# A change to a kernel

A Trainium2 kernel in Tile for eight cores. Each change is traced through the code before it is run; then its result is given, and at the end why.

## The inputs

From the reference program:

~~~python
kernel_name = 'mk_prb_d1_jaxref_r8_327a07'
_drawn_inputs = setup_float32
def setup_float32(seed: int=0):
    np.random.seed(seed)
    _w = jnp.asarray
    def _L0_attn_setup():
        import jax, jax.numpy as jnp
        import numpy as np
        D = 128
        K_LOW1 = D // 4
        K_LOW2 = D // 4
        def mix_precision_matmul(x, w):
            d = x.shape[-1]
            w1 = w[:K_LOW1]
            wh = w[K_LOW1:d - K_LOW2]
            w2 = w[d - K_LOW2:]
            y1 = jnp.matmul(x[..., :K_LOW1].astype(jnp.float16), w1.astype(jnp.float16)).astype(jnp.float32)
            yh = jnp.matmul(x[..., K_LOW1:d - K_LOW2], wh)
            y2 = jnp.matmul(x[..., d - K_LOW2:].astype(jnp.float16), w2.astype(jnp.float16)).astype(jnp.float32)
            return y1 + yh + y2
        key = jax.random.key(0)
        k1, k2, k3, k4 = jax.random.split(key, 4)
        B, N, d = (8, 256, D)
        x = jax.random.normal(k1, (B, N, d), dtype=jnp.float32)
        weight_qkv = jax.random.normal(k2, (d, 3 * d), dtype=jnp.float32) * d ** (-0.5)
        out_w = jax.random.normal(k3, (d, d), dtype=jnp.float32) * d ** (-0.5)
        out_b = jax.random.normal(k4, (d,), dtype=jnp.float32) * 0.01
        return {'x': x, 'weight_qkv': weight_qkv, 'out_w': out_w, 'out_b': out_b}
    _L0_attn_in = _L0_attn_setup()
    def _L0_ffn_setup():
        import jax, jax.numpy as jnp
        import numpy as np
        B, T = (2, 256)
        D_MODEL, D_HIDDEN = (128, 256)
        N_EXPERTS, TOP_K = (8, 2)
        N_TOKENS = B * T
        CAPACITY = 2 * N_TOKENS * TOP_K // N_EXPERTS
        key = jax.random.key(0)
        k_x, k_rw, k_w, k_v, k_o = jax.random.split(key, 5)
        x = jax.random.normal(k_x, (B, T, D_MODEL), jnp.float32)
        router_w = jax.random.normal(k_rw, (N_EXPERTS, D_MODEL), jnp.float32) * D_MODEL ** (-0.5)
        router_b = jnp.zeros((N_EXPERTS,), jnp.float32)
        W = jax.random.normal(k_w, (N_EXPERTS, D_MODEL, D_HIDDEN), jnp.float32) * D_MODEL ** (-0.5)
        V = jax.random.normal(k_v, (N_EXPERTS, D_MODEL, D_HIDDEN), jnp.float32) * D_MODEL ** (-0.5)
        W_out = jax.random.normal(k_o, (N_EXPERTS, D_HIDDEN, D_MODEL), jnp.float32) * D_HIDDEN ** (-0.5)
        return {'x': x, 'router_w': router_w, 'router_b': router_b, 'W': W, 'V': V, 'W_out': W_out}
    _L0_ffn_in = _L0_ffn_setup()
    _d = {'L0_attn_x': _L0_attn_in['x'], 'L0_attn_weight_qkv': _L0_attn_in['weight_qkv'], 'L0_attn_out_w': _L0_attn_in['out_w'], 'L0_attn_out_b': _L0_attn_in['out_b'], 'L0_ffn_router_w': _L0_ffn_in['router_w'], 'L0_ffn_router_b': _L0_ffn_in['router_b'], 'L0_ffn_W': _L0_ffn_in['W'], 'L0_ffn_V': _L0_ffn_in['V'], 'L0_ffn_W_out': _L0_ffn_in['W_out']}
    _x0 = _d['L0_attn_x']
    _d['L0_attn_x'] = jax.random.normal(jax.random.fold_in(jax.random.key(0), 1), (4, 1024, 128), dtype=_x0.dtype)
    del _x0
    return _d
def setup_float32(seed=0):
    import zlib
    import numpy as np
    out = dict(_drawn_inputs(seed))
    spreads = {'L0_ffn_router_b': (0.0, 0.1)}
    factors = {'L0_attn_out_b': 5.679}
    for name, (base, spread) in spreads.items():
        noise = np.random.default_rng([zlib.crc32(name.encode()), seed]).standard_normal(out[name].shape)
        drawn = base * np.exp(spread * noise) if base else spread * noise
        out[name] = jnp.asarray(drawn.astype(out[name].dtype))
    for name, factor in factors.items():
        out[name] = (out[name] * factor).astype(out[name].dtype)
    return out
def setup_inputs():
    return {k: jnp.asarray(v).astype(jnp.bfloat16) for k, v in setup_float32(0).items()}
~~~

## The kernel

This version passes the check below.

~~~python
from contextlib import ExitStack
from concourse import mybir
import concourse.bass as bass
A = mybir.AluOpType
AF = mybir.ActivationFunctionType
X = mybir.AxisListType.X
ET = mybir.EngineType
BF = mybir.dt.bfloat16
F32 = mybir.dt.float32
I32 = mybir.dt.int32
I16 = mybir.dt.int16
U16 = mybir.dt.uint16
ALL = [list(range(8))]
def input_shard_spec():
    e = ("core_a", "core_b", "hbm")
    return {
        "L0_attn_x": (("core_a", "core_b"), None, None),
        "L0_ffn_W": (e, None, None),
        "L0_ffn_V": (e, None, None),
        "L0_ffn_W_out": (e, None, None),
    }
def kernel(tc, ins, outs):
    nc = tc.nc
    xf = ins["L0_attn_x"].rearrange("b t d -> (b t) d")
    out = outs[0].rearrange("b t d -> (b t) d")
    xd = nc.dram_tensor("xn_rows", [4096, 144], I16)
    nc.scalar.preload_act_table_set("natural_log_exp_and_others")
    with tc.manual_schedule(engines={ET.PE, ET.Activation, ET.DVE, ET.Pool}), tc.sbuf_pool(name="sb", bufs=1) as sb, tc.psum_pool(name="ps", bufs=1) as ps, ExitStack() as stack:
        def S(shape, dtype=BF, name=None, **k):
            return sb.tile(shape, dtype, name=name, **k)
        def P(shape, dtype, name, tag, bufs):
            return ps.tile(shape, dtype, name=name, tag=tag, bufs=bufs)
        MTp = S([128, 192], name="MTp")
        MT = MTp[:, 32:64]
        MR = S([128, 8, 16], F32, name="MR")
        TL = S([128, 8, 2], F32, name="TL")
        YAs = [S([128, 8, 128], name=f"YA{h}") for h in range(2)]
        every = S([128, 8, 4, 128], name="every")
        nc.vector.memset(MTp[:], 0.0)
        cc = stack.enter_context(
            tc.collective(
                replica_groups=ALL,
                shared_outs=[MT, MR[:], TL[:], YAs[0][:], YAs[1][:], every[:], xd[:, :]],
                sems=13,
            )
        )
        sems = iter(list(cc.sems))
        def send(dst, src, acquire, **kw):
            recv = next(sems)
            inc = cc.remote_dma_broadcast_einops(dst, src, remote_sem=recv, **kw)
            cc.wait_inc(recv, inc, acquire=[acquire])
        x_sb = S([128, 8, 128], name="x_sb")
        xv = xf[:, :].rearrange("(j p) d -> p j d", p=128)
        nc.sync.dma_start(out=x_sb[:], in_=xv)
        rw_sb = S([128, 128], name="rw_sb")
        rb_bc = S([128, 8], name="rb_bc")
        wqkv = S([128, 384], name="wqkv")
        ow = S([128, 128], name="ow")
        w_e = S([128, 2, 256], name="w_e")
        wo_e = S([128, 2, 128], name="wo_e")
        nc.vector.memset(rw_sb[:], 0.0)
        nc.scalar.dma_start(out=rw_sb[0:8, :], in_=ins["L0_ffn_router_w"][:, :])
        nc.scalar.dma_start(out=rb_bc[:], in_=ins["L0_ffn_router_b"][:].partition_broadcast(128))
        nc.scalar.dma_start(out=wqkv[:], in_=ins["L0_attn_weight_qkv"][:, :])
        nc.scalar.dma_start(out=ow[:], in_=ins["L0_attn_out_w"][:, :])
        pid = nc.sync.partition_id()
        x_q = S([128, 4, 128], name="x_q")
        nc.sync.dma_start(out=w_e[:, 0, :], in_=ins["L0_ffn_W"][0, :, :])
        nc.sync.dma_start(out=w_e[:, 1, :], in_=ins["L0_ffn_V"][0, :, :])
        nc.sync.dma_start(out=wo_e[:], in_=ins["L0_ffn_W_out"][0, :, :].rearrange("(h p) d -> p h d", p=128))
        nc.sync.dma_start(out=x_q[:], in_=xf[bass.ds((pid % 2) * 512, 512), :].rearrange("(p i) d -> p i d", i=4))
        Wvo = S([128, 128], name="Wvo")
        nc.sync.dma_start(out=Wvo[127:128, :], in_=ins["L0_attn_out_b"][:].unsqueeze(0))
        def half(t, off, j):
            return t[:, bass.ds(off, 4), :][:, j, :]
        def xo(off, j):
            return half(x_sb, off, j)
        def xs(off, j):
            return half(x_sb, off, j)
        ident = S([128, 128], name="ident")
        U = S([128, 128], name="U")
        SL = S([128, 128], name="SL")
        ones = S([128, 128], name="ones")
        nc.vector.memset(ones[:], 1.0)
        eps = S([128, 1], F32, name="eps")
        nc.vector.memset(eps[:], 1e-5)
        xnT = S([128, 8, 128], name="xnT")
        nc.vector.memset(xnT[:].bitcast(I32), 0x3F803F80)
        NM = S([128, 4, 128], name="NM")
        nc.vector.memset(NM[:], 0.0)
        p_t = nc.tensor.partition_id()
        o_t = nc.tensor.snap((p_t % 2) * 4)
        p_v = nc.vector.partition_id()
        o_v = nc.vector.snap((p_v % 2) * 4)
        h_v = nc.vector.snap(4 - (p_v % 2) * 4)
        s_v = nc.vector.snap((p_v // 2) * 2 + (1 - p_v % 2))
        p_a = nc.scalar.partition_id()
        o_a = nc.scalar.snap((p_a % 2) * 4)
        nc.gpsimd.affine_select(
            out=ident[:], in_=ones[:], compare_op=A.is_equal, fill=0.0, base=0, pattern=[[-1, 128]], channel_multiplier=1
        )
        last = S([128, 128], name="last")
        nc.gpsimd.affine_select(
            out=last[:], in_=ones[:], compare_op=A.is_equal, fill=0.0, base=-127, pattern=[[0, 128]], channel_multiplier=1
        )
        Rm = S([128, 128], name="Rm")
        nc.vector.tensor_tensor(Rm[:], ident[:], last[:], A.subtract)
        it32 = S([128, 2, 2], I32, name="it32")
        itf = S([128, 1], F32, name="itf")
        nc.gpsimd.iota(it32[:, 0, :], pattern=[[0, 2]], base=0, channel_multiplier=1)
        p_g = nc.gpsimd.partition_id()
        o_g = nc.gpsimd.snap((p_g % 2) * 4)
        h_g = nc.gpsimd.snap(4 - (p_g % 2) * 4)
        s_g = nc.gpsimd.snap((p_g // 2) * 2 + (1 - p_g % 2))
        io8 = S([128, 2, 8, 4], U16, name="io8")
        nc.gpsimd.iota(io8[:], pattern=[[0, 2], [1, 8], [0, 4]], base=0, channel_multiplier=0)
        CS = S([128, 128], name="CS")
        nc.gpsimd.memset(CS[:, 0:1], 0.0)
        nc.gpsimd.memset(CS[:, 32:128], 4.0)
        nc.gpsimd.affine_select(
            out=U[:], in_=ones[:], compare_op=A.is_ge, fill=0.0, base=0, pattern=[[1, 128]], channel_multiplier=-1
        )
        nc.gpsimd.affine_select(
            out=SL[:], in_=ones[:], compare_op=A.is_gt, fill=0.0, base=0, pattern=[[-1, 128]], channel_multiplier=1
        )
        io256 = S([128, 256], BF, name="io256")
        nc.gpsimd.iota(io256[:], pattern=[[1, 256]], base=0, channel_multiplier=0, allow_small_or_imprecise_dtypes=True)
        iop = S([128, 2], F32, name="iop")
        nc.gpsimd.iota(iop[:], pattern=[[128, 2]], base=0, channel_multiplier=1, allow_small_or_imprecise_dtypes=True)
        shift = S([128, 8], F32, name="shift")
        nc.gpsimd.iota(shift[:], pattern=[[-512, 8]], base=-3328, channel_multiplier=0, allow_small_or_imprecise_dtypes=True)
        Dsb = S([128, 130], name="Dsb")
        nc.gpsimd.memset(Dsb[:, 129:130], 128.0)
        Vs = S([128, 8, 132], name="Vs")
        nc.gpsimd.memset(Vs[:, :, 128:129], 1.0)
        xg = S([128, 2, 144], I16, name="xg")
        nc.gpsimd.memset(xg[:], 0.0)
        ioq = S([128, 4, 128], BF, name="ioq")
        nc.gpsimd.iota(
            ioq[:], pattern=[[1, 4], [4, 128]], base=-256, channel_multiplier=0, allow_small_or_imprecise_dtypes=True
        )
        nc.vector.tensor_scalar(it32[:, 1, 0:1], it32[:, 0, 0:1], 3, None, A.bitwise_and)
        nc.vector.tensor_scalar(itf[:], it32[:, 1, 0:1], 0.0, None, A.is_equal)
        nc.vector.tensor_scalar(Dsb[:, 128:129], itf[:], -3968.0, 1024.0, A.mult, A.add)
        def warm(n, tag="s", bufs=2):
            w_ps = P([128, 4, 128], F32, f"warm{len(warms)}", tag, bufs)
            warms.append(w_ps)
            for _ in range(n):
                nc.tensor.matmul(
                    w_ps[:], lhsT=ones[:], rhs=ones[:].unsqueeze(1).to_broadcast([128, 4, 128]), start=True, stop=True
                )
        warms = []
        warm(4)
        MR0 = S([128, 8, 16], F32, name="MR0")
        nc.vector.memset(MR0[:], 0.0)
        regs = S([128, 4], F32, name="regs")
        nc.vector.tensor_copy(regs[:, 0:1], half(xnT, h_v, 0)[:, 0:1])
        nc.vector.tensor_copy(regs[:, 1:2], MR0[:, bass.ds(s_v, 1), :].rearrange("p a b -> p (a b)")[:, 0:1])
        st = S([128, 4, 6], F32, name="st")
        mr = S([128, 4, 4], F32, name="mr")
        lnv = S([128, 4], F32, name="lnv")
        nmean = S([128, 4], F32, name="nmean")
        for j in range(4):
            nc.vector.bn_stats(st[:, j, :], xo(o_v, j))
        for j in range(4):
            nc.vector.bn_aggr(mr[:, j, 0:2], st[:, j, :])
        xt_ps = P([128, 4, 128], BF, "xt_ps", "st", 2)
        for j in range(4):
            nc.tensor.transpose(xt_ps[:, j, :], xo(o_t, j), ident[:])
        xT = S([128, 4, 128], name="xT")
        nc.scalar.copy(xT[:], xt_ps[:])
        rwt_ps = P([128, 128], BF, "rwt_ps", "pv", 1)
        nc.tensor.transpose(rwt_ps[:], rw_sb[:], ident[:])
        warm(2)
        rwT = S([128, 8], name="rwT")
        nc.scalar.copy(rwT[:], rwt_ps[:, 0:8])
        nc.scalar.activation(lnv[:], mr[:, :, 1], AF.Ln, bias=eps[:, 0:1])
        nc.scalar.activation(mr[:, :, 2], lnv[:], AF.Exp, scale=-0.5)
        nc.scalar.preload_act_table_set("exp_and_others")
        nc.vector.tensor_scalar(nmean[:], mr[:, :, 0], -1.0, None, A.mult)
        nc.gpsimd.tensor_tensor(mr[:, :, 3], nmean[:], mr[:, :, 2], A.mult)
        send(MR[:], mr[:].rearrange("p j k -> p (j k)"), MR[:], repeat="R p f -> S p R f")
        sw_ps = P([128, 8], F32, "sw_ps", "s", 2)
        nc.tensor.matmul(sw_ps[:], lhsT=ones[:], rhs=rwT[:], start=True, stop=True)
        lg_ps = P([128, 4, 8], F32, "lg_ps", "m", 1)
        for j in range(4):
            nc.tensor.matmul(lg_ps[:, j, :], lhsT=xT[:, j, :], rhs=rwT[:], start=True, stop=True)
        t0 = S([128, 4, 8], F32, name="t0")
        dl = S([128, 4, 8], F32, name="dl")
        nc.vector.tensor_tensor(
            t0[:], sw_ps[:].unsqueeze(1).to_broadcast([128, 4, 8]), mr[:, :, 0].unsqueeze(2).to_broadcast([128, 4, 8]), A.mult
        )
        nc.vector.tensor_tensor(dl[:], lg_ps[:, 0:4, :], t0[:], A.subtract)
        xr = S([128, 4, 144], I16, name="xr")
        mx = S([128, 4, 8], F32, name="mx")
        mi = S([128, 4, 8], U16, name="mi")
        def lg(j):
            return xr[:, j, 128:144].bitcast(F32)
        def xn(j):
            return xr[:, j, 0:128].bitcast(BF)
        nc.vector.tensor_tensor(dl[:], dl[:], mr[:, :, 2].unsqueeze(2).to_broadcast([128, 4, 8]), A.mult)
        nc.vector.tensor_tensor(
            xr[:, :, 128:144].bitcast(F32), dl[:], rb_bc[:].unsqueeze(1).to_broadcast([128, 4, 8]), A.add
        )
        for j in range(4):
            nc.vector.max(mx[:, j, :], lg(j))
        for j in range(4):
            nc.vector.max_index(mi[:, j, :], mx[:, j, :], lg(j))
        eq = S([128, 2, 8, 4], name="eq")
        nc.vector.tensor_tensor(
            eq[:].rearrange("p k e j -> p e k j"),
            io8[:].rearrange("p k e j -> p e k j"),
            mi[:, :, 0:2].rearrange("p j k -> p k j").unsqueeze(1).to_broadcast([128, 8, 2, 4]),
            A.is_equal,
        )
        mask = S([128, 8, 4], name="mask")
        nc.vector.tensor_tensor(mask[:], eq[:, 0, :, :], eq[:, 1, :, :], A.add)
        xdv = xd[:, :].rearrange("(j r p) d -> j r p d", j=4, r=8)
        def send_row(j):
            dst = xdv[j].rearrange("r p d -> p r d")
            send(dst, xr[:, j, :], dst, repeat="R p f -> S p R f")
        xsn = S([128, 4, 128], name="xsn")
        def sibling(eng, j, off, core):
            m = MR[:, bass.ds(core, 1), :].rearrange("p a b -> p (a b)")[:, 4 * j + 2 : 4 * j + 4]
            eng.tensor_scalar(xsn[:, j, :], xs(off, j), m[:, 0:1], m[:, 1:2], A.mult, A.add)
        for j in (0, 3):
            nc.gpsimd.tensor_scalar(xn(j), xo(o_g, j), mr[:, j, 2:3], mr[:, j, 3:4], A.mult, A.add)
        send_row(0)
        sibling(nc.gpsimd, 2, h_g, s_g)
        send(MT, mask[:].rearrange("p e j -> p (e j)"), MT, rearrange="R p (S j) -> S p (R j)")
        wt_ps = P([128, 4, 128], F32, "wt_ps", "st", 2)
        for k in range(3):
            nc.tensor.matmul(wt_ps[:, k, :], lhsT=wqkv[:, 128 * k : 128 * k + 128], rhs=Rm[:], start=True, stop=True)
        nc.tensor.matmul(wt_ps[:, 3, :], lhsT=ow[:], rhs=ident[:], start=True, stop=True)
        warm(2)
        wT = S([128, 4, 128], name="wT")
        nc.scalar.copy(wT[:], wt_ps[:])
        for j in range(1, 3):
            nc.scalar.activation(xn(j), xo(o_a, j), AF.Identity, bias=mr[:, j, 3:4], scale=mr[:, j, 2:3])
        for j in range(1, 4):
            send_row(j)
        fold_ps = P([128, 2, 128], F32, "fold_ps", "pv", 1)
        nc.tensor.matmul(fold_ps[:, 0, :], lhsT=wT[:, 0, :], rhs=wT[:, 1, :], start=True, stop=True)
        nc.tensor.matmul(fold_ps[:, 1, :], lhsT=wT[:, 2, :], rhs=wT[:, 3, :], start=True, stop=True)
        warm(3)
        Aw = S([128, 128], name="Aw")
        nc.scalar.mul(Aw[:], fold_ps[:, 0, :], 128.0 ** -0.5)
        nc.scalar.copy(Wvo[0:127, :], fold_ps[0:127, 1, :])
        xno_ps = P([128, 4, 128], BF, "xno_ps", "st", 2)
        for j in range(4):
            nc.tensor.transpose(xno_ps[:, j, :], xn(j), ident[:])
        nc.scalar.copy(xnT[0:127, 0:4, :], xno_ps[0:127, :, :])
        qT = S([128, 4, 128], name="qT")
        for j in (0, 1, 3):
            sibling(nc.vector, j, h_v, s_v)
        xns_ps = P([128, 4, 128], BF, "xns_ps", "st", 2)
        for j in range(4):
            nc.tensor.transpose(xns_ps[:, j, :], xsn[:, j, :], ident[:])
        nc.vector.tensor_tensor_scan(CS[:, 1:32], ones[:, 0:31], MT[:, 0:31], 0.0, A.mult, A.add)
        ops = P([128, 1], F32, "ops", "pv", 1)
        rps = P([128, 128], F32, "rps", "m", 1)
        nc.tensor.matmul(ops[:], lhsT=CS[:], rhs=ones[:, 0:1], start=True, stop=True)
        nc.tensor.matmul(rps[:, 0:128], lhsT=MTp[:, 32:160], rhs=U[:], start=True, stop=False)
        nc.tensor.matmul(rps[:, 0:128], lhsT=MTp[:, 31:159], rhs=SL[:], start=False, stop=True)
        G = S([128, 256], name="G")
        nc.vector.tensor_scalar(G[:], io256[:], ops[:, 0:1], None, A.is_ge)
        nc.vector.tensor_copy(xnT[0:127, 4:8, :], xns_ps[0:127, :, :])
        nc.scalar.copy(Dsb[:, 0:128], rps[:, 0:128])
        tin = S([128, 2], F32, name="tin")
        rowi = S([128, 2], I32, name="rowi")
        junk = S([128, 2, 128], name="junk")
        tl = S([128, 8, 2], F32, name="tl")
        q_ps = P([128, 512], F32, "q_ps", "s", 2)
        nc.tensor.matmul(q_ps[:], lhsT=Aw[:], rhs=xnT[:, 0:4, :].rearrange("p j t -> p (j t)"), start=True, stop=True)
        qv = q_ps[:].rearrange("p (t i) -> p i t", i=4)
        nc.scalar.copy(qT[:, 0, :], qv[:, 0, :])
        nc.scalar.copy(qT[:, 1:4, :], qv[:, 1:4, :])
        def slots():
            cps = [P([128, 130], F32, f"cps{h}", ("pv", "m")[h], 1) for h in range(2)]
            for h in range(2):
                nc.tensor.matmul(cps[h][:], lhsT=G[:, 128 * h : 128 * h + 128], rhs=Dsb[:], start=True, stop=True)
            for h in range(2):
                nc.vector.tensor_scalar(
                    junk[:, h, :], cps[h][:, 0:128], iop[:, h : h + 1], 2944.0, A.is_le, A.add, accum_out=tin[:, h : h + 1]
                )
                nc.vector.tensor_tensor(rowi[:, h : h + 1], tin[:, h : h + 1], cps[h][:, 128:129], A.add)
                nc.gpsimd.indirect_dma_start(
                    out=xg[:, h, :],
                    out_offset=None,
                    in_=xd[:, :],
                    in_offset=bass.IndirectOffsetOnAxis(ap=rowi[:, h : h + 1], axis=0),
                    bounds_check=4095,
                    oob_is_err=False,
                )
            cpss.extend(cps)
        cpss = []
        tb = S([128, 2], F32, name="tb")
        def tcopy():
            for h in range(2):
                nc.scalar.copy(tb[:, h : h + 1], cpss[h][:, 129:130])
        def toks():
            for h in range(2):
                nc.vector.scalar_tensor_tensor(
                    tl[:, :, h], tb[:, h : h + 1].to_broadcast([128, 8]), tin[:, h : h + 1], shift[:], A.add, A.add
                )
            send(TL[:].rearrange("p r j -> p (r j)"), tl[:].rearrange("p e j -> p (e j)"), TL[:], rearrange="R p (S j) -> S p (R j)")
        Soh = S([128, 8, 2, 512], name="Soh")
        ioqf = ioq[:].rearrange("p i t -> p (i t)")
        def onehot(eng, e, h):
            eng.tensor_scalar(Soh[:, e, h, :], ioqf, TL[:, e, h : h + 1], None, A.is_equal)
        sqs = {}
        def square(e, h):
            sqs[e, h] = S([128, 512], name=f"sq{e}{h}")
            nc.scalar.activation(sqs[e, h][:], ioqf, AF.Square, scale=-1.0, bias=TL[:, e, h : h + 1])
        def onehot_act(e, h):
            nc.scalar.activation(Soh[:, e, h, :], sqs[e, h][:], AF.Relu, scale=-1.0, bias=1.0)
        def values(g):
            v_ps = P([128, 4, 128], F32, f"v_ps{g}", "st", 2)
            for j in range(4):
                nc.tensor.matmul(v_ps[:, j, :], lhsT=xnT[:, 4 * g + j, :], rhs=Wvo[:], start=True, stop=True)
            nc.scalar.copy(Vs[:, 4 * g : 4 * g + 4, 0:128], v_ps[:])
        att = S([128, 4, 128], F32, name="att")
        rinv = S([128, 4], F32, name="rinv")
        sps, qms, PTs, pvs = {}, {}, {}, {}
        mms = []
        def scores(i, now=True):
            s_ps = P([128, 1024], F32, f"s_ps{i}", "s", 2)
            for g in range(2):
                nc.tensor.matmul(
                    s_ps[:, 512 * g : 512 * g + 512],
                    lhsT=qT[:, i, :],
                    rhs=xnT[:, 4 * g : 4 * g + 4, :].rearrange("p j t -> p (j t)"),
                    start=True,
                    stop=True,
                )
            sps[i] = s_ps
            if now:
                rowmax(i)
        def rowmax(i):
            nc.vector.tensor_reduce(NM[:, i, 127:128], sps[i][:], axis=X, op=A.max, negate=True)
        def scores_only(i):
            scores(i, False)
        def qm(i):
            q = P([128, 128], F32, f"qm_ps{i}", "m", 1)[:] if i < 3 else mms[1][:, 128:256]
            nc.tensor.matmul(q, lhsT=ident[:], rhs=qT[:, i, :], start=True, stop=False)
            nc.tensor.matmul(q, lhsT=NM[:, i, :], rhs=ident[:], start=False, stop=True)
            qms[i] = S([128, 128], name=f"qm{i}")
            nc.scalar.copy(qms[i][:], q)
        sts = {}
        def pm(i, g):
            st_ps = sts[i, g] = P([128, 4, 128], F32, f"st_ps{i}{g}", "st", 2)
            for j in range(4):
                nc.tensor.matmul(st_ps[:, j, :], lhsT=xnT[:, 4 * g + j, :], rhs=qms[i][:], start=True, stop=True)
        def px(i, g):
            if g == 0:
                PTs[i] = S([128, 8, 128], name=f"PT{i}", tag="PT", bufs=4)
            nc.scalar.activation(PTs[i][:, 4 * g : 4 * g + 4, :], sts[i, g][:], AF.Exp)
        def pv(i):
            pvs[i] = P([128, 129], F32, f"pv_ps{i}", "m" if i % 2 else "pv", 1)
            for j in range(8):
                nc.tensor.matmul(pvs[i][:], lhsT=PTs[i][:, j, :], rhs=Vs[:, j, 0:129], start=(j == 0), stop=(j == 7))
        def recip(i):
            nc.vector.reciprocal(rinv[:, i : i + 1], pvs[i][:, 128:129])
        def attm(i):
            nc.scalar.mul(att[:, i, :], pvs[i][:, 0:128], rinv[:, i : i + 1])
        def attg(i):
            nc.gpsimd.tensor_scalar(att[:, i, :], pvs[i][:, 0:128], rinv[:, i : i + 1], None, A.mult)
        def xadd(i):
            nc.gpsimd.tensor_tensor(att[:, i, :], att[:, i, :], x_q[:, i, :], A.add)
        Ys = [S([128, 128], name=f"Y{h}") for h in range(2)]
        exs, xgTs, hTs, ths = {}, {}, {}, {}
        gmx = S([128, 2, 8], F32, name="gmx")
        gs = S([128, 4, 2], F32, name="gs")
        def ex_tr(h):
            if h == 0:
                exs[0] = P([128, 512], F32, "ex0", "pv", 1)
                exs[1] = P([128, 1024], F32, "ex1", "s", 2)
            xgt_ps = exs[1][:, 512 + 64 * h : 576 + 64 * h].bitcast(BF)
            nc.tensor.transpose(xgt_ps, xg[:, h, 0:128].bitcast(BF), ident[:])
            xgTs[h] = S([128, 128], name=f"xgT{h}")
            nc.scalar.copy(xgTs[h][:], xgt_ps)
        def ex_ab(h):
            for k in (1, 0):
                for c in range(2):
                    nc.tensor.matmul(
                        exs[h][:, 256 * k + 128 * c : 256 * k + 128 * c + 128],
                        lhsT=w_e[:, k, 128 * c : 128 * c + 128],
                        rhs=xgTs[h][:],
                        start=True,
                        stop=True,
                    )
        def gm(h):
            nc.vector.max(gmx[:, h, :], xg[:, h, 128:144].bitcast(F32))
        def gz():
            nc.vector.tensor_tensor(gs[:, 0, :], gmx[:, :, 0], gmx[:, :, 1], A.add)
            le = xg[:, :, 128:144].bitcast(F32)[:, :, bass.ds(p_v, 1)].rearrange("p h a -> p (h a)")
            nc.vector.scalar_tensor_tensor(gs[:, 1, :], gs[:, 0, :], -0.5, le, A.mult, A.add)
        def tz():
            nc.scalar.activation(gs[:, 2, :], gs[:, 1, :], AF.Tanh)
        def wz():
            nc.vector.tensor_scalar(gs[:, 3, :], gs[:, 2, :], 0.5, 0.5, A.mult, A.add)
        def ex_t(h):
            ths[h] = S([128, 256], F32, name=f"th{h}")
            nc.scalar.activation(ths[h][:], exs[h][:, 256:512], AF.Tanh, scale=0.5)
        def ex_h(h):
            gb = S([128, 256], F32, name=f"gb{h}")
            nc.vector.scalar_tensor_tensor(gb[:], ths[h][:], 1.0, exs[h][:, 256:512], A.add, A.mult)
            hTs[h] = S([128, 2, 128], name=f"hT{h}")
            nc.vector.scalar_tensor_tensor(
                hTs[h][:].rearrange("p c s -> p (c s)"), gb[:], 0.5, exs[h][:, 0:256], A.mult, A.mult
            )
        def ex_y(h):
            y_ps = exs[1][:, 640:768] if h else P([128, 128], F32, "y_ps", "m", 1)[:]
            for c in range(2):
                nc.tensor.matmul(y_ps, lhsT=hTs[h][:, c, :], rhs=wo_e[:, c, :], start=(c == 0), stop=(c == 1))
            nc.scalar.mul(Ys[h][:], y_ps, gs[:, 3, h : h + 1])
            send(YAs[h][:], Ys[h][:], YAs[h][:], repeat="R p f -> S p R f")
        mps = []
        def base_tiles():
            mm = [P([128, 1024], F32, f"m_ps{k}", "s", 2) for k in range(2)]
            mms.extend(mm)
            mps.extend(mm[1 - i % 2][:, 512 * (i // 2) : 512 * (i // 2) + 128] for i in range(4))
        def comb(i, h, es):
            for e in es:
                nc.tensor.matmul(
                    mps[i],
                    lhsT=Soh[:, e, h, 128 * i : 128 * i + 128],
                    rhs=YAs[h][:, e, :],
                    start=(h == 0 and e == es[0]),
                    stop=(h == 1 and e == es[-1]),
                )
        def comb0(i):
            comb(i, 0, (0, 1, 2, 4, 3, 5, 6, 7))
        def comb1(i):
            comb(i, 1, (1, 2, 3, 4, 5, 6, 7, 0))
        res = S([128, 4, 128], name="res")
        outr = out.rearrange("(r p i) d -> p r i d", r=8, i=4)
        def finish(i):
            nc.vector.tensor_tensor(res[:, i, :], mps[i], att[:, i, :], A.add)
            send(every[:, :, i, :], res[:, i, :], every[:, :, i, :], repeat="R p f -> S p R f")
            if i % 2:
                nc.sync.dma_start(out=outr[:, :, i - 1 : i + 1, :], in_=every[:, :, i - 1 : i + 1, :])
        slots()
        scores(0)
        tcopy()
        values(0)
        toks()
        scores(1)
        values(1)
        qm(0)
        scores(2)
        pm(0, 0)
        pm(0, 1)
        px(0, 0)
        qm(1)
        px(0, 1)
        ex_tr(0)
        pm(1, 0)
        ex_ab(0)
        px(1, 0)
        ex_t(0)
        gm(0)
        gm(1)
        onehot(nc.vector, 4, 0)
        gz()
        ex_h(0)
        pm(1, 1)
        ex_tr(1)
        px(1, 1)
        tz()
        qm(2)
        wz()
        scores_only(3)
        rowmax(3)
        base_tiles()
        onehot(nc.gpsimd, 0, 0)
        onehot(nc.gpsimd, 1, 0)
        onehot(nc.gpsimd, 2, 0)
        ex_ab(1)
        pm(2, 0)
        ex_y(0)
        pv(0)
        ex_t(1)
        px(2, 0)
        recip(0)
        pm(2, 1)
        attm(0)
        qm(3)
        pv(1)
        px(2, 1)
        ex_h(1)
        onehot(nc.gpsimd, 3, 0)
        pm(3, 0)
        ex_y(1)
        recip(1)
        px(3, 0)
        attm(1)
        onehot(nc.gpsimd, 0, 1)
        xadd(0)
        xadd(1)
        onehot(nc.vector, 5, 0)
        onehot(nc.vector, 6, 0)
        onehot(nc.vector, 7, 0)
        pm(3, 1)
        px(3, 1)
        pv(2)
        onehot(nc.vector, 1, 1)
        onehot(nc.vector, 2, 1)
        comb0(0)
        recip(2)
        attm(2)
        square(7, 1)
        comb0(2)
        comb0(1)
        onehot(nc.vector, 3, 1)
        onehot_act(7, 1)
        onehot(nc.vector, 4, 1)
        onehot(nc.vector, 5, 1)
        onehot(nc.vector, 6, 1)
        xadd(2)
        pv(3)
        recip(3)
        attm(3)
        xadd(3)
        comb1(0)
        finish(0)
        comb1(1)
        finish(1)
        comb1(2)
        finish(2)
        comb0(3)
        comb1(3)
        finish(3)
~~~

## The check

Each version is built for the chip and then run in the instruction-level simulator with its race detector on. The run must end, and the outputs must be finite and agree with the reference within bounds. A version can fail by a data race, a semaphore race, a deadlock, NaN or inf, wrong values, a read of memory that it has not written, or a refusal by the build. The simulator fills memory that was never written with NaN and refuses most reads of bytes that still belong to an earlier tile. Tile gives a tile its slot at its first write; tiles of one tag take their slots in the order in which the code first writes them, while other ready work may be reordered; a deadlock over slots is found when the kernel is built.

## Change 1, to the kernel above

~~~diff
--- before.py
+++ after.py
@@ -294,14 +294,11 @@
                 )
             cpss.extend(cps)
         cpss = []
-        tb = S([128, 2], F32, name="tb")
-        def tcopy():
-            for h in range(2):
-                nc.scalar.copy(tb[:, h : h + 1], cpss[h][:, 129:130])
         def toks():
+            cps = cpss
             for h in range(2):
                 nc.vector.scalar_tensor_tensor(
-                    tl[:, :, h], tb[:, h : h + 1].to_broadcast([128, 8]), tin[:, h : h + 1], shift[:], A.add, A.add
+                    tl[:, :, h], cps[h][:, 129:130].to_broadcast([128, 8]), tin[:, h : h + 1], shift[:], A.add, A.add
                 )
             send(TL[:].rearrange("p r j -> p (r j)"), tl[:].rearrange("p e j -> p (e j)"), TL[:], rearrange="R p (S j) -> S p (R j)")
         Soh = S([128, 8, 2, 512], name="Soh")
@@ -323,7 +320,7 @@
         rinv = S([128, 4], F32, name="rinv")
         sps, qms, PTs, pvs = {}, {}, {}, {}
         mms = []
-        def scores(i, now=True):
+        def scores(i):
             s_ps = P([128, 1024], F32, f"s_ps{i}", "s", 2)
             for g in range(2):
                 nc.tensor.matmul(
@@ -334,12 +331,7 @@
                     stop=True,
                 )
             sps[i] = s_ps
-            if now:
-                rowmax(i)
-        def rowmax(i):
-            nc.vector.tensor_reduce(NM[:, i, 127:128], sps[i][:], axis=X, op=A.max, negate=True)
-        def scores_only(i):
-            scores(i, False)
+            nc.vector.tensor_reduce(NM[:, i, 127:128], s_ps[:], axis=X, op=A.max, negate=True)
         def qm(i):
             q = P([128, 128], F32, f"qm_ps{i}", "m", 1)[:] if i < 3 else mms[1][:, 128:256]
             nc.tensor.matmul(q, lhsT=ident[:], rhs=qT[:, i, :], start=True, stop=False)
@@ -442,7 +434,6 @@
                 nc.sync.dma_start(out=outr[:, :, i - 1 : i + 1, :], in_=every[:, :, i - 1 : i + 1, :])
         slots()
         scores(0)
-        tcopy()
         values(0)
         toks()
         scores(1)
@@ -450,35 +441,34 @@
         qm(0)
         scores(2)
         pm(0, 0)
-        pm(0, 1)
         px(0, 0)
         qm(1)
+        pm(0, 1)
         px(0, 1)
         ex_tr(0)
         pm(1, 0)
         ex_ab(0)
         px(1, 0)
         ex_t(0)
+        pm(1, 1)
+        ex_tr(1)
         gm(0)
         gm(1)
         onehot(nc.vector, 4, 0)
         gz()
         ex_h(0)
-        pm(1, 1)
-        ex_tr(1)
-        px(1, 1)
         tz()
         qm(2)
         wz()
-        scores_only(3)
-        rowmax(3)
+        px(1, 1)
+        scores(3)
         base_tiles()
         onehot(nc.gpsimd, 0, 0)
         onehot(nc.gpsimd, 1, 0)
         onehot(nc.gpsimd, 2, 0)
         ex_ab(1)
+        ex_y(0)
         pm(2, 0)
-        ex_y(0)
         pv(0)
         ex_t(1)
         px(2, 0)
~~~

### Trace

**Step 1. The hunks in order.**
- Hunk 1 drops `tb` (8 bytes per partition) and `tcopy`. `toks` now reads `cps[h][:, 129:130]` from PSUM, tags "pv" and "m", on the Vector engine.
- Hunks 2 and 3 fold `rowmax` into `scores` and drop `scores_only`. They touch tag "s" and `NM[:, i, 127:128]`.
- Hunk 4 drops the `tcopy()` call.
- Hunk 5 moves `pm(0, 1)` behind `px(0, 0)` and `qm(1)`, moves `pm(1, 1)` and `ex_tr(1)` ahead of `gm(0)`, moves `px(1, 1)` behind `wz()`, replaces the two score calls by `scores(3)`, and puts `ex_y(0)` ahead of `pm(2, 0)`. It touches tags "st", "m" and "s" and tile `ex1`.

**Step 2. Operands of the new `toks`.** The instruction is `scalar_tensor_tensor(tl[:, :, h], cps[h][:, 129:130].to_broadcast([128, 8]), tin[:, h : h + 1], shift[:], A.add, A.add)`. The first tensor is in PSUM, the second (`shift`) in SBUF, and the pointer scalar in SBUF. The Trainium skill's PSUM page allows a VectorE instruction at most one tensor input from PSUM and does not count pointer scalars, so this is one. Everything starts at partition 0, so the quadrant hazard does not arise. The output `tl` is F32 in SBUF. Column 129 lies inside `[128, 130]`. GpSimd does not take part.

**Step 3. Are the value and its writer the same?** Column 129 is written by `nc.tensor.matmul(cps[h][:], lhsT=G[...], rhs=Dsb[:], start=True, stop=True)`, with `Dsb[:, 129:130]` set to 128.0. The old path copied that F32 value to an F32 tile, so no rounding disappears or appears. `cpss.extend(cps)` runs inside `slots()`, before `toks()`, so `cpss[0]` and `cpss[1]` exist. No remaining line names `tb` or `tcopy`.

**Step 4. Does the longer life of `cps` block a slot?** `cps[0]` has "pv" (one slot), whose next tile is `ex0` in `ex_tr(0)`. `cps[1]` has "m" (one slot), next `qm_ps0` in `qm(0)`. The last reader is now Vector's `toks`.

Vector order is: `junk`/`rowi` for h = 0 and 1, the max of `scores(0)`, `toks` h = 0 and 1, then the max of `scores(1)`. PE order is: cps matmuls, `scores(0)`, `values(0)`, `scores(1)`, `values(1)`, `qm(0)`. The only PE work `toks` stands behind is `scores(0)`, which is ahead of `qm(0)` on PE. `scores(1)` needs the slot of `q_ps`, freed by the Activation copies into `qT`. No cycle forms.

**Step 5. `scores(3)`.** The old calls wrote the matmuls and then `rowmax(3)` directly after. The new body ends with the same `tensor_reduce` on `s_ps`. Are `sps[i]` or the removed names used elsewhere? `sps[i] = s_ps` stays, and the printed list no longer calls `rowmax` or `scores_only`. The instruction sequence for i = 3 is identical.

**Step 6. Tag "st" (two slots, one bank each).** First writes run `v_ps0`, `v_ps1`, `st00`, `st01`, `st10`, `st11`, `st20`, `st21`, the same order as before.
- PE now runs `pm(0,0)`, `qm(1)`, `pm(0,1)`. Activation runs `px(0,0)`, the `qms[1]` copy, `px(0,1)`.
- `px(0,0)` needs `pm(0,0)`, the copy needs `qm(1)`, and `px(0,1)` needs `pm(0,1)`: each producer appears in the same order as its consumer.
- `qm(1)` needs the "m" slot freed by the Activation copy of `qm_ps0`, which is ahead of `px(0,0)`, and `NM[:, 1, :]` from the second row max. Both are earlier.
- `pm(1,0)` reuses `st00`, freed by `px(0,0)`. `pm(1,1)` reuses `st01`, freed by `px(0,1)`, which stands ahead of the `xgTs[0]` copy on Activation.
- `pm(2,0)` reuses `st10`, freed by `px(1,0)`. `pm(2,1)` reuses `st11`, freed by the later `px(1,1)`, tested next.

**Step 7. Late `px(1, 1)`.** Activation now runs `px(1,0)`, `ex_t(0)`, the `xgTs[1]` copy, `tz`, the `qms[2]` copy, `px(1,1)`, the `Ys[0]` mul. `tz` needs `gz` on Vector, which needs `gm(0)`, `gm(1)` and, by queue order, `onehot(4, 0)` with its `TL` receive. That `TL` send is fed by `toks`, far earlier on every core.

Does Vector need anything behind `tz` before `gz`? No: `ex_h(0)` needs only `ex_t(0)` and `ex_ab(0)`, and `wz` comes after. PE runs `pm(1,1)`, `ex_tr(1)`, `qm(2)`, `scores(3)`. `qm(2)` needs the "m" slot freed by the `qms[1]` copy, already past. `PT1` is first written by `px(1,0)`, and its reader `pv(1)` comes after `px(1,1)` in the list.

**Step 8. Early `ex_tr(1)` and the banks of `ex1`.** `ex1` is `[128, 1024]` F32, two banks. Its transposes sit in the second: columns 512–575 for h = 0 and 576–639 for h = 1. Could the h = 1 transpose write while Activation still reads the h = 0 part of that bank? PE runs `ex_ab(0)` first, whose `rhs=xgTs[0][:]` waits for that very copy, so the read has finished. The later `ex_ab(1)` writes columns 0–511, the other bank. `ex_y(1)` accumulates in 640–767, and no transpose follows its start, so its written bits survive. The input `xg[:, 1, 0:128]` comes from the gather in `slots()`, and the copy tracks that gather.

**Step 9. Tag "s" (two slots of two banks).** Order of first writes: `s_ps0`, `s_ps1`, `s_ps2`, `ex1`, `s_ps3`, then `m_ps1` in `qm(3)`, then `m_ps0` in `comb0(1)`. `ex1` needs `s_ps1` free (second row max), and `s_ps3` needs `s_ps2` free (third). Both maxima precede `gm(0)` on Vector. `m_ps1` takes the slot left by the last max; `m_ps0` waits for `ex1`, ended by `ex_y(1)`, ahead of `comb0(1)`.

**Step 10. `ex_y(0)` before `pm(2, 0)`.** PE now waits for `hTs[0]` there. `ex_h(0)` on Vector stands before `wz` and needs nothing of `pm(2,0)`. `y_ps` takes "m" after the `qms[2]` copy. Its reader multiplies by `gs[:, 3, 0:1]`, and `wz` needs only `tz`, ahead of it on Activation. `px(2,0)` stays behind that mul and `ex_t(1)`. "m" order stays `qm_ps2`, `y_ps`, `pv_ps1`. `pv(0)` takes "pv" once `ex_h(0)` has read `ex0`. No cycle here.

**Step 11. Sends.** The 13 semaphores are drawn by `next(sems)` in trace order: `toks`, `ex_y(0)`, `ex_y(1)` and the four `finish` sends keep their order, and their number is unchanged. No send has been swapped with another, and the Pool operations keep their places around them.

**Step 12. Weighing.** No fault was met. Values are unchanged, the one new operand is legal, and every moved producer stays ahead of its consumer on all four ordered queues. The riskiest new access is Vector's PSUM read in `toks` holding "m" and "pv"; it closes because `toks()` depends on PE only up to `scores(0)`, ahead of `qm(0)`. The forecast is a pass.

Verdict before the run: it passes the check (chance of passing: 92 in 100).

### Result

The version passed the check.

## Why change 1 passed

A near version read memory that it had not written, or went out of bounds:

~~~text
concourse.bass_interp.WorkerFailure: Worker process crashed during simulation: 1 (exit code 1), 2 (exit code 1), 3 (exit code 1), 4 (exit code 1), 5 (exit code 1), 6 (exit code 1), 8 (exit code 1)
Worker 1 raised RuntimeError: Attempt to read data for sbuf tensor gs_333 (id: 72) accessed memory that's uninitialized
(The other workers' errors are in this exception's `raised`, and on stderr.)
~~~

From that version to this one:

~~~diff
--- before.py
+++ after.py
@@ -295,12 +295,9 @@
             cpss.extend(cps)
         cpss = []
-        tb = S([128, 2], F32, name="tb")
-        def tcopy():
-            for h in range(2):
-                nc.scalar.copy(tb[:, h : h + 1], cpss[h][:, 129:130])
         def toks():
+            cps = cpss
             for h in range(2):
                 nc.vector.scalar_tensor_tensor(
-                    tl[:, :, h], tb[:, h : h + 1].to_broadcast([128, 8]), tin[:, h : h + 1], shift[:], A.add, A.add
+                    tl[:, :, h], cps[h][:, 129:130].to_broadcast([128, 8]), tin[:, h : h + 1], shift[:], A.add, A.add
                 )
             send(TL[:].rearrange("p r j -> p (r j)"), tl[:].rearrange("p e j -> p (e j)"), TL[:], rearrange="R p (S j) -> S p (R j)")
@@ -324,5 +321,5 @@
         sps, qms, PTs, pvs = {}, {}, {}, {}
         mms = []
-        def scores(i, now=True):
+        def scores(i):
             s_ps = P([128, 1024], F32, f"s_ps{i}", "s", 2)
             for g in range(2):
@@ -335,10 +332,5 @@
                 )
             sps[i] = s_ps
-            if now:
-                rowmax(i)
-        def rowmax(i):
-            nc.vector.tensor_reduce(NM[:, i, 127:128], sps[i][:], axis=X, op=A.max, negate=True)
-        def scores_only(i):
-            scores(i, False)
+            nc.vector.tensor_reduce(NM[:, i, 127:128], s_ps[:], axis=X, op=A.max, negate=True)
         def qm(i):
             q = P([128, 128], F32, f"qm_ps{i}", "m", 1)[:] if i < 3 else mms[1][:, 128:256]
@@ -443,5 +435,4 @@
         slots()
         scores(0)
-        tcopy()
         values(0)
         toks()
@@ -453,11 +444,11 @@
         px(0, 0)
         qm(1)
+        pm(0, 1)
+        px(0, 1)
         ex_tr(0)
-        pm(0, 1)
+        pm(1, 0)
         ex_ab(0)
-        px(0, 1)
+        px(1, 0)
         ex_t(0)
-        pm(1, 0)
-        px(1, 0)
         pm(1, 1)
         ex_tr(1)
@@ -467,5 +458,4 @@
         gz()
         ex_h(0)
-        ex_y(0)
         tz()
         qm(2)
@@ -478,4 +468,5 @@
         onehot(nc.gpsimd, 2, 0)
         ex_ab(1)
+        ex_y(0)
         pm(2, 0)
         pv(0)
@@ -486,7 +477,7 @@
         attm(0)
         qm(3)
-        ex_h(1)
         pv(1)
         px(2, 1)
+        ex_h(1)
         onehot(nc.gpsimd, 3, 0)
         pm(3, 0)
~~~

The near version broke at the expert output's scaling factor. Before its send, `ex_y(h)` runs `nc.scalar.mul(Ys[h][:], y_ps, gs[:, 3, h : h + 1])`, and column 3 of `gs` is written only by `wz`: `nc.vector.tensor_scalar(gs[:, 3, :], gs[:, 2, :], 0.5, 0.5, A.mult, A.add)`. For a read, the dependency that Tile adds can only lead to a write already in the traced code.

In the near version `ex_y(0)` stood after `ex_h(0)` and before `tz()` and `wz()`. The multiply then met bytes with no earlier writer, and the run stopped on `gs_333` "accessed memory that's uninitialized". The message names the tensor, not the instruction. Of the lines that differ, the early `ex_y(0)` is the one that puts a read of `gs` ahead of its writer.

Change 1 also moves `ex_y(0)` earlier, but only to just before `pm(2, 0)`. The printed order stays `gz()`, `ex_h(0)`, `tz()`, `qm(2)`, `wz()`, ..., `ex_ab(1)`, `ex_y(0)`, so the multiply waits for `wz`. The deciding rule, write before read in the traced order, comes from the code and the check's statement.

The new PSUM read in `toks` is legal too: the Trainium skill's PSUM page allows a VectorE instruction one PSUM tensor input, and `cps[h][:, 129:130]` is the only one.

On a chip. No chip run of this version is shown, and a pass in the simulator leaves that open.

The trace in hindsight. The forecast was right. Step 10 decides it, but only partly: it names `gs[:, 3, 0:1]` and `wz`, yet asks about a cycle and does not say that `wz()` is written before `ex_y(0)`, which is the protection.

Step 4 is false in "The only PE work `toks` stands behind is `scores(0)`". `toks` also reads `cps[h]` and `tin`, so it stands behind the two `cps` matmuls as well. These too precede `qm(0)` on PE, so the conclusion holds.

Step 8 names the wrong reader in "the copy tracks that gather". The copy into `xgTs[1]` reads PSUM; it is the transpose that reads `xg[:, 1, 0:128]` and so waits for the gather. The order it relies on still holds.

The recount of Step 11 agrees: `MR`, four rows and `MT` make 6, and `toks`, two `ex_y` and four `finish` make 7, in all 13.

The pass settles the slot orders of tags "st", "s", "m" and "pv".

To carry over. When a block is moved earlier in a hand-ordered kernel, look up the writer of every operand it reads, small scalar columns such as `gs[:, 3, :]` included, and check that the writer's call still stands ahead of it.
